# A change to a kernel

A Trainium2 kernel in raw Bass for eight cores. Each change is traced through the code before it is run; then its result is given, and at the end why.

## The inputs

From the reference program:

~~~python
kernel_name = 'mk_seq_postln_d1_jaxref_1024_752de4'
def setup_inputs(seed: int = 0):
    np.random.seed(seed)
    _w = jnp.asarray
    def _L0_attn_setup():
        import jax, jax.numpy as jnp
        import numpy as np
        D_MODEL = 1024
        B, S = (4, 4096)
        def _linear_scan(x_scan, a):
            def combine(l, r):
                al, xl = l
                ar, xr = r
                return (al * ar, ar * xl + xr)
            _, h = jax.lax.associative_scan(combine, (a, x_scan), axis=1)
            return h
        key = jax.random.key(seed)
        ks = jax.random.split(key, 4)
        scale = 1.0 / np.sqrt(D_MODEL)
        return {'x': jax.random.normal(ks[0], (B, S, D_MODEL), dtype=jnp.float32), 'Wg': jax.random.normal(ks[1], (D_MODEL, D_MODEL), dtype=jnp.float32) * scale, 'bg': jnp.zeros((D_MODEL,), dtype=jnp.float32), 'Wv': jax.random.normal(ks[2], (D_MODEL, D_MODEL), dtype=jnp.float32) * scale, 'bv': jnp.zeros((D_MODEL,), dtype=jnp.float32), 'Wd': jax.random.normal(ks[3], (D_MODEL, D_MODEL), dtype=jnp.float32) * scale, 'bd': jnp.ones((D_MODEL,), dtype=jnp.float32)}
    _L0_attn_in = _L0_attn_setup()
    def _L0_ffn_setup():
        import jax, jax.numpy as jnp
        import numpy as np
        DIM = 1024
        def _reference_tuple_inner(x, W_r, W_k, W_v, mu_r, mu_k):
            B, T, C = x.shape
            x_prev = jnp.concatenate([jnp.zeros((B, 1, C), x.dtype), x[:, :-1, :]], axis=1)
            xr = mu_r * x + (1.0 - mu_r) * x_prev
            xk = mu_k * x + (1.0 - mu_k) * x_prev
            r = jax.nn.sigmoid(jnp.einsum('btc,dc->btd', xr, W_r))
            k = jnp.einsum('btc,dc->btd', xk, W_k)
            k_act = jnp.square(jax.nn.relu(k))
            out = r * jnp.einsum('btc,dc->btd', k_act, W_v)
            new_state = x[:, -1, :]
            return (out, new_state)
        key = jax.random.key(seed)
        ks = jax.random.split(key, 6)
        B, T, C = (8, 2048, DIM)
        x = jax.random.normal(ks[0], (B, T, C), dtype=jnp.float32)
        s = 1.0 / np.sqrt(C)
        W_r = jax.random.uniform(ks[1], (C, C), jnp.float32, -s, s)
        W_k = jax.random.uniform(ks[2], (C, C), jnp.float32, -s, s)
        W_v = jax.random.uniform(ks[3], (C, C), jnp.float32, -s, s)
        mu_r = jax.random.uniform(ks[4], (C,), jnp.float32)
        mu_k = jax.random.uniform(ks[5], (C,), jnp.float32)
        return {'x': x, 'W_r': W_r, 'W_k': W_k, 'W_v': W_v, 'mu_r': mu_r, 'mu_k': mu_k}
    _L0_ffn_in = _L0_ffn_setup()
    _d = {
        "L0_attn_x": _L0_attn_in["x"],
        "L0_attn_Wg": _L0_attn_in["Wg"],
        "L0_attn_bg": _L0_attn_in["bg"],
        "L0_attn_Wv": _L0_attn_in["Wv"],
        "L0_attn_bv": _L0_attn_in["bv"],
        "L0_attn_Wd": _L0_attn_in["Wd"],
        "L0_attn_bd": _L0_attn_in["bd"],
        "L0_ffn_W_r": _L0_ffn_in["W_r"],
        "L0_ffn_W_k": _L0_ffn_in["W_k"],
        "L0_ffn_W_v": _L0_ffn_in["W_v"],
        "L0_ffn_mu_r": _L0_ffn_in["mu_r"],
        "L0_ffn_mu_k": _L0_ffn_in["mu_k"],
    }
    _x0 = _d["L0_attn_x"]
    _d["L0_attn_x"] = jax.random.normal(jax.random.fold_in(jax.random.key(seed), 1), (8, 4096, 1024), dtype=_x0.dtype)
    del _x0
    return _d
~~~

## The kernel

This version passes the check below. Parts that the changes do not touch are left out, as marked.

~~~python
import contextlib
import numpy as np
import concourse.bass as bass
import concourse.mybir as mybir
from concourse.bass_utils import run_bass_kernel_spmd
F32 = mybir.dt.float32
BF16 = mybir.dt.bfloat16
AF = mybir.ActivationFunctionType
ALU = mybir.AluOpType
D = 1024
NB = 8
T = 8
N = 512
SEQ = T * N
EPS = 1e-5
LAST = T - 1
H = N // 2
UNITS = [(t, k) for t in range(T) for k in range(NB)]
UIDX = {tk: u for u, tk in enumerate(UNITS)}
NU = len(UNITS)
NSLOT = NU + NB * T
END = NSLOT
STAT_AT = {t: 8 * t + 11 for t in range(T)}
STAT_AT.update({T + t: NU + 8 * t + (11 if t < T - 2 else 10) for t in range(T - 1)})
Q_STATS = {s: q for q, s in STAT_AT.items()}
Q_FIRST = {s + 1: q for q, s in STAT_AT.items()}
Q_SECOND = {s + 2: q for q, s in STAT_AT.items()}
Q_THIRD = {s + 3: q for q, s in STAT_AT.items()}
Q_FOURTH = {s + 4: q for q, s in STAT_AT.items()}
SUM_AT = {}
SQ_AT = {}
# ... lines 32 to 51 left out
MIX_AT = {}
# ... lines 53 to 56 left out
W_AT = {20 + 3 * i: (i // 4, i % 4) for i in range(12)}
ZUSE = {t: (t % 2, t // 2 + 1) for t in range(T)}
def build_nc():
    nc = bass.Bass("TRN2", target_bir_lowering=False)
    xt = nc.dram_tensor("xt", [T, 2, 128, 4 * N], F32, kind="ExternalInput").ap()
    wg_d = nc.dram_tensor("wg", [NB, 128, 1024], F32, kind="ExternalInput").ap()
    wv_d = nc.dram_tensor("wv", [NB, 128, 1024], F32, kind="ExternalInput").ap()
    wd_d = nc.dram_tensor("wd", [NB, 128, 1024], F32, kind="ExternalInput").ap()
    wr_d = nc.dram_tensor("wr", [NB, 128, 1024], F32, kind="ExternalInput").ap()
    wk_d = nc.dram_tensor("wk", [NB, 128, 1024], F32, kind="ExternalInput").ap()
    wo_d = nc.dram_tensor("wvf", [NB, 128, 1024], F32, kind="ExternalInput").ap()
    bpk_d = nc.dram_tensor("bpk", [128, 40], F32, kind="ExternalInput").ap()
    yt = nc.dram_tensor("yt", [T, 128, NB * N], F32, kind="ExternalOutput").ap()
    y1d = nc.dram_tensor("y1d", [128, NB * SEQ], F32, kind="Internal").ap()
    y1d3 = y1d.rearrange("p (k n) -> p k n", k=NB)
    es = contextlib.ExitStack()
    with es:
        def sb(name, shape, dt, stack=es):
            return stack.enter_context(nc.sbuf_tensor(name, shape, dt))
# ... lines 76 to 85 left out
        zs = sb("zs", [128, 4 * N], BF16)
        zq = sb("zq", [128, 4 * N], F32)
        acc = sb("acc", [128, 2 * N], F32)
        zqs = sb("zqs", [128, N], BF16)
        var = sb("var", [128, N], F32)
        bpk = sb("bpk_s", [128, 40], F32)
        ones = sb("ones", [128, 128], BF16)
        carry = sb("carry", [128, NB], F32)
        eps = sb("eps", [128, 1], F32)
        part_a = contextlib.ExitStack()
        wgb = sb("wgb", [128, 8192], BF16, part_a)
        wvb = sb("wvb", [128, 8192], BF16, part_a)
        wdb = sb("wdb", [128, 8192], BF16, part_a)
        xres = sb("xres", [128, 4 * N], F32, part_a)
        sg = sb("sg", [128, 2 * N], F32, part_a)
        aa = sb("aa", [128, 2 * N], F32, part_a)
        part_a.close()
        rb = [sb("r0", [128, NB * N], F32), sb("r1", [128, NB * N], F32)]
        kab = [sb("kab0", [128, NB * N], BF16), sb("kab1", [128, NB * N], BF16)]
# ... lines 105 to 107 left out
        bank = [es.enter_context(nc.psum_tensor(f"b{i}", [128, N], F32)) for i in range(6)]
        psm = es.enter_context(nc.psum_tensor("psm", [128, N], F32))
        psq = es.enter_context(nc.psum_tensor("psq", [128, N], F32))
        def sem(name):
            return es.enter_context(nc.semaphore(name))
# ... lines 113 to 121 left out
        s_yo = [[sem(f"y{i}_out{h}") for h in range(2)] for i in range(2)]
        s_trio, s_grp, s_stat = sem("trio"), sem("grp"), sem("stat")
        s_sg, s_tv, s_sd = sem("sg_done"), sem("tv_done"), sem("sd_done")
        s_msq, s_rs, s_zq = sem("msq"), sem("rs"), sem("zq_done")
        s_rl, s_kab, s_r = sem("rl_done"), sem("kab_done"), sem("r_done")
        s_xs, s_scan, s_var, s_sub, s_app = sem("xs"), sem("scan"), sem("var_done"), sem("sub"), sem("app")
        s_myk, s_myr, s_xk, s_xr, s_om = sem("muy_k"), sem("muy_r"), sem("xk_mix"), sem("xr_mix"), sem("om")
        s_aff, s_car, s_z, s_zs, s_res = sem("aff"), sem("car"), sem("z_add"), sem("zs_done"), sem("res_add")
        s_rend, s_zsv, s_end_st, s_end_sq = sem("res_end"), sem("zs_end"), sem("end_stat"), sem("end_msq")
        s_end_var, s_end_ln, s_end_rs = sem("end_var"), sem("end_ln"), sem("end_rs")
        s_end_sub, s_end_app, s_end_out = sem("end_sub"), sem("end_app"), sem("end_out")
        s_omu, s_zero = sem("omu"), sem("y1_zero")
        s_add1, s_add2, s_add3, s_zqs = sem("sq_add1"), sem("sq_add2"), sem("sq_add3"), sem("zqs_done")
        block = es.enter_context(nc.Block())
        zqb = zq[:, :].bitcast(BF16)
        xf = y1a[:, 0:NB * N]
        y1buf = [y1a, z0]
        xk = [xra, xbf[1]]
        xr = [xbf[0], xrb]
        xin = [xbf[0], xbf[1], xra]
        def blk(t, k):
            return t[:, k * N:(k + 1) * N]
        def ring(t, i, n):
            return t[:, (i % n) * N:(i % n + 1) * N]
        def zcols(q, lo, hi):
            if q >= T:
                return rb[(q - T) % 2][:, lo * N:hi * N]
            return (z0, z1)[ZUSE[q][0]][:, lo * N:hi * N]
        def z3(q, h):
            return zcols(q, 4 * h, 4 * h + 4).rearrange("p (k n) -> p k n", k=4)
        def y1now(t, k):
            return y1buf[t % 2][:, k * (N + 1) + 1:(k + 1) * (N + 1)]
        def half1(k, h):
            first = k * (N + 1) + 1 + h * H
            return y1buf[LAST % 2][:, first:first + H]
        def y1prev(t, k):
            return y1buf[t % 2][:, k * (N + 1):k * (N + 1) + N]
        rend = rb[LAST % 2]
        endv = var
        pm = (psm, bank[(24 * LAST + 32) % 6])
        pq = (psq, bank[(24 * LAST + 33) % 6])
        def cols(h):
            return slice(h * H, (h + 1) * H)
        def half(t, k, h):
            return t[:, k * N + h * H:k * N + (h + 1) * H]
        def halves(t, k, n, h):
            return t[:, k * N:(k + n) * N].rearrange("p (k n) -> p k n", k=n)[:, :, h * H:(h + 1) * H]
        def over4(t):
            return bass.AP(t, 0, [[N, 128], [0, 4], [1, H]])
        mean4 = bass.AP(psm, 0, [[N, 128], [0, 4], [1, N]])
        rstd4 = bass.AP(psq, 0, [[N, 128], [0, 4], [1, N]])
        def wt(w, k, kc):
            return w[:, (k * 8 + kc) * 128:(k * 8 + kc + 1) * 128]
        @block.sync
        def _(sp):
            for k in range(NB):
                sp.dma_start(out=blk(xf, k), in_=xt[0, k // 4][:, (k % 4) * N:(k % 4 + 1) * N]).then_inc(s_xf[k], 16)
            sp.dma_start(out=bpk[:, :], in_=bpk_d).then_inc(s_bpk, 16)
            def load_res(u):
                t, k = UNITS[u]
                sp.wait_ge(s_z, u - 3 if u >= 12 else u - 7)
                sp.dma_start(out=ring(xres, u, 4), in_=xt[t, k // 4][:, (k % 4) * N:(k % 4 + 1) * N]).then_inc(s_xres[u % 4], 16)
            def load_y1(t, k):
                b, n = ZUSE[t]
                sp.wait_ge(s_st[b][k // 4], 16 * n)
                if t == 0:
                    sp.wait_ge(s_zero, 1)
                    sp.dma_start(out=y1now(0, k), in_=y1d3[:, k, 0:N]).then_inc(s_y1[k], 16)
                    return
                b, n = ZUSE[t - 1]
                sp.wait_ge(s_st[b][k // 4], 16 * n)
                if t == 1:
                    sp.wait_ge(s_st[0][0], 16 * ZUSE[6][1])
                    sp.wait_ge(s_st[0][1], 16 * ZUSE[6][1])
                else:
                    sp.wait_ge(s_res, 8 * (t - 2) + k + 1)
                sp.dma_start(out=y1buf[t % 2][:, k * (N + 1):(k + 1) * (N + 1)],
                             in_=y1d3[:, k, t * N - 1:(t + 1) * N]).then_inc(s_y1[k], 16)
            def store(q, h):
                sp.wait_ge(s_app, 2 * q + h + 1)
                if q < T:
                    sp.dma_start(out=y1d3[:, 4 * h:4 * h + 4, q * N:(q + 1) * N],
                                 in_=z3(q, h)).then_inc(s_st[ZUSE[q][0]][h], 16)
                else:
                    sp.dma_start(out=yt[q - T][:, 4 * h * N:(4 * h + 4) * N],
                                 in_=zcols(q, 4 * h, 4 * h + 4)).then_inc(s_yo[(q - T) % 2][h], 16)
            for s in range(END):
                if 8 <= s + 3 < NU:
                    load_res(s + 3)
                if s in Q_THIRD:
                    store(Q_THIRD[s], 0)
                if s in Q_FOURTH:
                    store(Q_FOURTH[s], 1)
                if s == 44:
                    for k in range(NB):
                        load_y1(0, k)
                if s == NU - 1:
                    for k in range(NB):
                        load_y1(1, k)
                if s >= NU + 7:
                    t, j = (s - NU - 7) // 8 + 2, (s - NU - 7) % 8
                    if t < T and j < 3:
                        for k in ((0, 1), (2, 3, 4), (5, 6, 7))[j]:
                            load_y1(t, k)
            yl = yt[LAST].rearrange("p (k n) -> p k n", k=NB)
            for h in range(2):
                for j in range(2):
                    sp.wait_ge(s_end_app, 2 * h + j + 1)
                    sp.dma_start(out=yl[:, 4 * j:4 * j + 4, cols(h)],
                                 in_=halves(rend, 4 * j, 4, h)).then_inc(s_end_out, 16)
            for i in range(2):
                for h in range(2):
                    sp.wait_ge(s_yo[i][h], 16 * (T // 2 - i))
            sp.wait_ge(s_end_out, 64)
        @block.gpsimd
        def _(g):
            def load_x(t, h):
                if t >= 3:
                    last = UIDX[(t - 3, NB - 1)]
                    g.wait_ge(s_trio, 3 * last + 3)
                g.dma_start(out=xin[t % 3][:, 4 * h * N:(4 * h + 4) * N], in_=xt[t, h]).then_inc(s_xbf[t % 3], 16)
            def load_wa(k):
                cols = slice(k * 1024, (k + 1) * 1024)
                g.dma_start(out=wgb[:, cols], in_=wg_d[k]).then_inc(s_wa[k][0], 16)
                g.dma_start(out=wvb[:, cols], in_=wv_d[k]).then_inc(s_wa[k][1], 16)
                g.dma_start(out=wdb[:, cols], in_=wd_d[k]).then_inc(s_wa[k][2], 16)
            load_wa(0)
            g.wait_ge(s_xf[4], 16)
            for k in range(1, 4):
                load_wa(k)
            def affine(u):
                g.wait_ge(s_sd, u + 1)
                g.tensor_scalar(out=ring(aa, u, 2), in0=ring(aa, u, 2), scalar1=0.998, scalar2=0.001,
                                op0=ALU.mult, op1=ALU.add).then_inc(s_aff, 1)
            def z_add(u):
                t, k = UNITS[u]
                g.wait_ge(s_scan, u + 1)
                zb = zcols(t, k, k + 1)
                g.tensor_copy(out=carry[:, k:k + 1], in_=zb[:, N - 1:N]).then_inc(s_car, 1)
                g.wait_ge(s_car, u + 1)
                if t == 0:
                    residual = blk(xf, k)
                else:
                    g.wait_ge(s_xres[u % 4], 16 * (u // 4 - 1))
                    residual = ring(xres, u, 4)
                g.tensor_tensor(out=zb, in0=zb, in1=residual, op=ALU.add).then_inc(s_z, 1)
            def pair_sum(q, k):
                if q < T:
                    g.wait_ge(s_z, UIDX[(q, 4 + k)] + 1)
                else:
                    g.wait_ge(s_res, 8 * (q - T) + 4 + k + 1)
                if q >= 1:
                    g.wait_ge(s_stat, q)
                g.tensor_tensor(out=blk(zs, k), in0=zcols(q, k, k + 1), in1=zcols(q, 4 + k, 5 + k),
                                op=ALU.add).then_inc(s_zs, 1)
            def res_add(t, k):
                g.wait_ge(s_om, 8 * t + k + 1)
                zb = blk(rb[t % 2], k)
                g.tensor_tensor(out=zb, in0=zb, in1=y1now(t, k), op=ALU.add).then_inc(s_res, 1)
            for s in range(END):
                if s < NU:
# ... lines 283 to 298 left out
                if s == 12:
                    g.wait_ge(s_z, 8)
                    g.memset(bass.AP(y1a, 0, [[NB * (N + 1), 128], [N + 1, NB]]), 0.0).then_inc(s_zero, 1)
                if s in W_AT:
                    of, c = W_AT[s]
                    cols_c = slice(c * 2048, (c + 1) * 2048)
                    if of == 0:
                        g.dma_start(out=wrb[:, cols_c].rearrange("p (k n) -> p k n", k=2), in_=wr_d[2 * c:2 * c + 2].rearrange("k p n -> p k n")).then_inc(s_wr, 16)
                    elif of == 1:
                        g.dma_start(out=wob[:, cols_c].rearrange("p (k n) -> p k n", k=2), in_=wo_d[2 * c:2 * c + 2].rearrange("k p n -> p k n")).then_inc(s_wo, 16)
                    else:
                        g.dma_start(out=wkb[:, cols_c].rearrange("p (k n) -> p k n", k=2), in_=wk_d[2 * c:2 * c + 2].rearrange("k p n -> p k n")).then_inc(s_wk, 16)
            def res_half(j):
                h, k = j // 8, j % 8
                g.wait_ge(s_om, 8 * LAST + j + 1)
                zb = half(rend, k, h)
                g.tensor_tensor(out=zb, in0=zb, in1=half1(k, h), op=ALU.add).then_inc(s_res, 1)
            def pair_half(h, k):
                g.wait_ge(s_res, 8 * LAST + 8 * h + 4 + k + 1)
                g.tensor_tensor(out=half(zs, k, h), in0=half(rend, k, h), in1=half(rend, 4 + k, h),
                                op=ALU.add).then_inc(s_zs, 1)
            for h in range(2):
                for k in range(NB - h):
                    res_half(8 * h + k)
                    if h == 1 and 4 <= k < 6:
                        pair_half(h, k - 4)
        @block.scalar
        def _(a):
            a.wait_ge(s_bpk, 16)
            a.wait_ge(s_const, 4)
            def evac(u):
                t, k = UNITS[u]
                b = 3 * (u % 2)
                if u >= 2:
                    a.wait_ge(s_scan, u - 1)
                a.wait_ge(s_trio, 3 * u + 1)
# ... lines 335 to 342 left out
            def square(q, p):
                if q < T:
                    a.wait_ge(s_z, UIDX[(q, 2 * p + 1)] + 1)
                else:
                    a.wait_ge(s_res, 8 * (q - T) + 2 * p + 2)
                if p >= 2:
                    a.wait_ge(s_add1, q + 1)
                elif q >= 1:
                    a.wait_ge(s_zqs, q)
                a.activation(out=zq[:, (p % 2) * 2 * N:(p % 2 + 1) * 2 * N], in_=zcols(q, 2 * p, 2 * p + 2),
                             func=AF.Square).then_inc(s_zq, 1)
            def square_mean(q):
                a.wait_ge(s_stat, q + 1)
                a.activation(out=var[:, :], in_=psm[:, :], func=AF.Square).then_inc(s_msq, 1)
            def rstd(q):
                a.wait_ge(s_var, q + 1)
                a.activation(out=var[:, :], in_=var[:, :], func=AF.Ln, bias=eps[:, 0:1]).then_inc(s_msq, 1)
                a.wait_ge(s_msq, 2 * q + 2)
                a.activation(out=psq[:, :], in_=var[:, :], func=AF.Exp, scale=-0.5).then_inc(s_rs, 1)
            def relu(n):
                t, k = n // 8, n % 8
                gidx = 24 * t + k
                a.wait_ge(s_grp, gidx + 1)
                if n >= 2:
                    a.wait_ge(s_kab, n - 1)
                else:
                    a.wait_ge(s_scan, NU)
                a.activation(out=ring(rl, n, 2), in_=bank[gidx % 6][:, :], func=AF.Relu).then_inc(s_rl, 1)
            def relu_square(n):
                t, k = n // 8, n % 8
                a.wait_ge(s_rl, n + 1)
                if t >= 2:
                    a.wait_ge(s_grp, 24 * (t - 2) + 24)
                a.activation(out=blk(kab[t % 2], k), in_=ring(rl, n, 2), func=AF.Square).then_inc(s_kab, 1)
            def gate(n):
                t, k = n // 8, n % 8
                gidx = 24 * t + 8 + k
                a.wait_ge(s_grp, gidx + 1)
                if t >= 2:
                    a.wait_ge(s_yo[t % 2][k // 4], 16 * (t // 2))
                a.activation(out=blk(rb[t % 2], k), in_=bank[gidx % 6][:, :], func=AF.Sigmoid).then_inc(s_r, 1)
            def muy_k(t, k):
                a.wait_ge(s_y1[k], 16 * (t + 1))
                if t == 1 and k < 2:
                    a.wait_ge(s_xr, 8)
                elif 8 * t + k >= 2:
                    a.wait_ge(s_xk, 8 * t + k - 1)
                a.activation(out=ring(muy, k, 2), in_=y1now(t, k), func=AF.Copy,
                             scale=bpk[:, 32 + k:33 + k]).then_inc(s_myk, 1)
            def muy_r(t, k):
                a.wait_ge(s_y1[k], 16 * (t + 1))
                if t == 0 and k < 2:
                    a.wait_ge(s_xk, 8)
                elif t == 1 and k < 2:
                    a.wait_ge(s_scan, NU)
                else:
                    a.wait_ge(s_xr, 8 * t + k - 1)
                a.activation(out=ring(muy2 if t else muy, k, 2), in_=y1now(t, k), func=AF.Copy,
                             scale=bpk[:, 24 + k:25 + k]).then_inc(s_myr, 1)
            for s in range(END):
                if s in Q_FIRST:
# ... lines 404 to 419 left out
                if NU - 15 <= s < NU - 7:
                    muy_k(0, s - NU + 15)
                if NU - 7 <= s < NU + 1:
                    muy_r(0, s - NU + 7)
                for t, k in MIX_AT.get(s, ()):
                    muy_k(t, k)
                    muy_r(t, k)
                if s in Q_FIRST:
                    rstd(Q_FIRST[s])
            def square_half(h, k, n, added, count):
                a.wait_ge(added, count)
                if h == 0 and k == 0:
                    a.wait_ge(s_stat, 2 * T - 1)
                a.activation(out=halves(zqb, k, n, h), in_=halves(rend, k, n, h), func=AF.Square).then_inc(s_zq, 1)
            def statistics(h):
                a.wait_ge(s_end_st, h + 1)
                a.activation(out=endv[:, cols(h)], in_=pm[h][:, 0:H], func=AF.Square).then_inc(s_end_sq, 1)
                a.wait_ge(s_end_var, h + 1)
                a.activation(out=endv[:, cols(h)], in_=endv[:, cols(h)], func=AF.Ln,
                             bias=eps[:, 0:1]).then_inc(s_end_ln, 1)
                a.wait_ge(s_end_ln, h + 1)
                a.activation(out=pq[h][:, 0:H], in_=endv[:, cols(h)], func=AF.Exp,
                             scale=-0.5).then_inc(s_end_rs, 1)
            for k in range(0, NB, 2):
                square_half(0, k, 2, s_res, 8 * LAST + k + 2)
            statistics(0)
            for k in range(0, 6, 2):
                square_half(1, k, 2, s_res, 8 * LAST + 8 + k + 2)
            square_half(1, 6, 1, s_res, 8 * LAST + 8 + 7)
            square_half(1, 7, 1, s_rend, 1)
            statistics(1)
        @block.vector
        def _(v):
            v.memset(ones[:, :], 1.0 / D).then_inc(s_const, 1)
            v.memset(zs[:, 0:N], 0.0).then_inc(s_const, 1)
            v.memset(carry[:, :], 0.0).then_inc(s_const, 1)
            v.memset(eps[:, :], EPS).then_inc(s_const, 1)
            for k in range(NB):
                v.wait_ge(s_xf[k], 16)
                v.tensor_copy(out=blk(xbf[0], k), in_=blk(xf, k)).then_inc(s_xc, 1)
            v.wait_ge(s_bpk, 16)
            v.wait_ge(s_const, 4)
            v.tensor_scalar(out=omu[:, :], in0=bpk[:, 24:40], scalar1=-1.0, scalar2=1.0,
                            op0=ALU.mult, op1=ALU.add).then_inc(s_omu, 1)
            v.wait_ge(s_omu, 1)
            def product(u):
                b = 3 * (u % 2)
                v.wait_ge(s_sg, u + 1)
                v.wait_ge(s_tv, u + 1)
                v.tensor_tensor(out=ring(sg, u, 2), in0=ring(sg, u, 2), in1=bank[b + 1][:, :],
                                op=ALU.mult).then_inc(s_xs, 1)
            def scan(u):
                t, k = UNITS[u]
                v.wait_ge(s_aff, u + 1)
                v.wait_ge(s_xs, u + 1)
                if t >= 1:
                    v.wait_ge(s_car, UIDX[(t - 1, k)] + 1)
                b, n = ZUSE[t]
                if n >= 2:
                    v.wait_ge(s_st[b][k // 4], 16 * (n - 1))
                v.tensor_tensor_scan(out=zcols(t, k, k + 1), data0=ring(aa, u, 2), data1=ring(sg, u, 2),
                                     initial=carry[:, k:k + 1], op0=ALU.mult, op1=ALU.add).then_inc(s_scan, 1)
            def variance(q):
                v.wait_ge(s_msq, 2 * q + 1)
                v.tensor_tensor(out=var[:, :], in0=psq[:, :], in1=var[:, :],
                                op=ALU.subtract).then_inc(s_var, 1)
            def centre(q, h):
                v.wait_ge(s_zs, 4 * q + 4)
                v.wait_ge(s_zq, 4 * q + 4)
                v.tensor_tensor(out=z3(q, h), in0=z3(q, h), in1=mean4, op=ALU.subtract).then_inc(s_sub, 1)
            def scale(q, h):
                v.wait_ge(s_rs, q + 1)
                v.wait_ge(s_sub, 2 * q + h + 1)
                v.tensor_tensor(out=z3(q, h), in0=z3(q, h), in1=rstd4, op=ALU.mult).then_inc(s_app, 1)
            def add_first(q):
                v.wait_ge(s_zq, 4 * q + 2)
                v.tensor_tensor(out=acc[:, :], in0=zq[:, 0:2 * N], in1=zq[:, 2 * N:4 * N],
                                op=ALU.add).then_inc(s_add1, 1)
            def add_second(q):
                v.wait_ge(s_zq, 4 * q + 4)
                v.tensor_tensor(out=zq[:, 0:2 * N], in0=zq[:, 0:2 * N], in1=zq[:, 2 * N:4 * N],
                                op=ALU.add).then_inc(s_add2, 1)
            def add_third(q):
                v.wait_ge(s_add2, q + 1)
                v.tensor_tensor(out=acc[:, :], in0=acc[:, :], in1=zq[:, 0:2 * N], op=ALU.add).then_inc(s_add3, 1)
                v.wait_ge(s_add3, q + 1)
                if q >= 1:
                    v.wait_ge(s_stat, q)
                v.tensor_tensor(out=zqs[:, :], in0=acc[:, 0:N], in1=acc[:, N:2 * N],
                                op=ALU.add).then_inc(s_zqs, 1)
            def mix_k(t, k):
                v.wait_ge(s_myk, 8 * t + k + 1)
                if t == 0:
                    v.wait_ge(s_zero, 1)
                if t < 2:
                    v.wait_ge(s_trio, 3 * UIDX[((5, 7)[t], NB - 1)] + 3)
                else:
                    v.wait_ge(s_grp, 24 * (t - 2) + 8)
                v.scalar_tensor_tensor(out=blk(xk[t % 2], k), in0=y1prev(t, k), scalar=omu[:, 8 + k:9 + k],
                                       in1=ring(muy, k, 2), op0=ALU.mult, op1=ALU.add).then_inc(s_xk, 1)
            def mix_r(t, k):
                v.wait_ge(s_myr, 8 * t + k + 1)
                if t == 0:
                    v.wait_ge(s_trio, 3 * UIDX[(6, NB - 1)] + 3)
                elif t == 1:
                    v.wait_ge(s_z, NU)
                else:
                    v.wait_ge(s_grp, 24 * (t - 2) + 16)
                v.scalar_tensor_tensor(out=blk(xr[t % 2], k), in0=y1prev(t, k), scalar=omu[:, k:k + 1],
                                       in1=ring(muy2 if t else muy, k, 2), op0=ALU.mult,
                                       op1=ALU.add).then_inc(s_xr, 1)
            def gated(t, k):
                gidx = 24 * t + 16 + k
                v.wait_ge(s_r, 8 * t + k + 1)
                v.wait_ge(s_grp, gidx + 1)
                zb = blk(rb[t % 2], k)
                v.tensor_tensor(out=zb, in0=zb, in1=bank[gidx % 6][:, :], op=ALU.mult).then_inc(s_om, 1)
            for s in range(END):
                if s in ADD1_AT and s < NU + 8:
# ... lines 539 to 569 left out
                if NU - 7 <= s < NU + 1:
                    mix_r(0, s - NU + 7)
                for t, k in MIX_AT.get(s, ()):
                    mix_k(t, k)
                    mix_r(t, k)
            def gated_half(j):
                h, k = j // 8, j % 8
                v.wait_ge(s_r, 8 * LAST + k + 1)
                v.wait_ge(s_grp, 24 * LAST + 16 + j + 1)
                zb = half(rend, k, h)
                v.tensor_tensor(out=zb, in0=zb, in1=bank[(24 * LAST + 16 + j) % 6][:, 0:H],
                                op=ALU.mult).then_inc(s_om, 1)
            def variance_half(h):
                v.wait_ge(s_end_sq, h + 1)
                v.tensor_tensor(out=endv[:, cols(h)], in0=pq[h][:, 0:H], in1=endv[:, cols(h)],
                                op=ALU.subtract).then_inc(s_end_var, 1)
            def centre_half(h, j):
                zb = halves(rend, 4 * j, 4, h)
                v.tensor_tensor(out=zb, in0=zb, in1=over4(pm[h]), op=ALU.subtract).then_inc(s_end_sub, 1)
            def scale_half(h, j):
                v.wait_ge(s_end_rs, h + 1)
                v.wait_ge(s_end_sub, 2 * h + j + 1)
                zb = halves(rend, 4 * j, 4, h)
                v.tensor_tensor(out=zb, in0=zb, in1=over4(pq[h]), op=ALU.mult).then_inc(s_end_app, 1)
            def pair_first(k):
                v.wait_ge(s_res, 8 * LAST + 4 + k + 1)
                if k == 0:
                    v.wait_ge(s_stat, 2 * T - 1)
                v.tensor_tensor(out=half(zs, k, 0), in0=half(rend, k, 0), in1=half(rend, 4 + k, 0),
                                op=ALU.add).then_inc(s_zsv, 1)
            for j in range(6):
                gated_half(j)
            for j in range(6, 10):
                gated_half(j)
                pair_first(j - 6)
            gated_half(10)
            variance_half(0)
            gated_half(11)
            centre_half(0, 0)
            gated_half(12)
            centre_half(0, 1)
            gated_half(13)
            scale_half(0, 0)
            gated_half(14)
            gated_half(15)
            v.wait_ge(s_om, 8 * LAST + 16)
            v.tensor_tensor(out=half(rend, 7, 1), in0=half(rend, 7, 1), in1=half1(7, 1),
                            op=ALU.add).then_inc(s_rend, 1)
            v.wait_ge(s_res, 8 * LAST + 15)
            v.tensor_tensor(out=half(zs, 2, 1), in0=half(rend, 2, 1), in1=half(rend, 6, 1),
                            op=ALU.add).then_inc(s_zsv, 1)
            v.wait_ge(s_rend, 1)
            v.tensor_tensor(out=half(zs, 3, 1), in0=half(rend, 3, 1), in1=half(rend, 7, 1),
                            op=ALU.add).then_inc(s_zsv, 1)
            scale_half(0, 1)
            variance_half(1)
            centre_half(1, 0)
            centre_half(1, 1)
            scale_half(1, 0)
            scale_half(1, 1)
        @block.tensor
        def _(p):
            p.wait_ge(s_const, 4)
            for _ in range(36):
                p.matmul(out=psm[:, :], lhsT=ones[:, :], rhs=zs[:, 0:N], start=True, stop=True)
            def trio(u):
                t, k = UNITS[u]
                b = 3 * (u % 2)
                if u == 0:
# ... lines 639 to 659 left out
            def group(t, i):
# ... lines 661 to 663 left out
                if old < 0:
                    u = NU - 2 + gidx // 3
                    p.wait_ge((s_sg, s_xs, s_sd)[gidx % 3], u + 1)
                else:
                    p.wait_ge((s_rl, s_r, s_om)[old % 24 // 8], 8 * (old // 24) + old % 8 + 1)
                w = (wkb, wrb, wob)[kind]
                rhs = (xk[t % 2], xr[t % 2], kab[t % 2])[kind]
# ... lines 671 to 682 left out
            def stats(q):
                if q >= 1:
                    p.wait_ge(s_app, 2 * q)
                for k in range(4):
                    p.wait_ge(s_zs, 4 * q + k + 1)
                    p.matmul(out=psm[:, :], lhsT=ones[:, :], rhs=blk(zs, k), start=(k == 0), stop=(k == 3))
                p.wait_ge(s_zqs, q + 1)
                p.matmul(out=psq[:, :], lhsT=ones[:, :], rhs=zqs[:, :], start=True, stop=True).then_inc(s_stat, 1)
            for s in range(END):
# ... lines 692 to 700 left out
            def out_half(j):
                h, k = j // 8, j % 8
                gidx = 24 * LAST + 16 + j
                if j < 6:
                    p.wait_ge(s_r, 8 * LAST + j + 3)
                else:
                    p.wait_ge(s_om, 8 * LAST + j - 5)
                for kc in range(NB):
                    if j == 0:
                        p.wait_ge(s_kab, 8 * LAST + kc + 1)
                    mm = p.matmul(out=bank[gidx % 6][:, 0:H], lhsT=wt(wob, k, kc), rhs=half(kab[LAST % 2], kc, h),
                                  start=(kc == 0), stop=(kc == NB - 1))
                mm.then_inc(s_grp, 1)
            def stat_half(h):
                if h == 0:
                    p.wait_ge(s_app, 2 * (2 * T - 1))
                else:
                    p.wait_ge(s_om, 8 * LAST + 12)
                sums = 4 * (2 * T - 1)
                for k in range(NB - 2 * h):
                    p.wait_ge(s_zq, sums + 4 * h + k // 2 + 1)
                    p.matmul(out=pq[h][:, 0:H], lhsT=ones[:, :], rhs=half(zqb, k, h), start=(k == 0),
                             stop=(k == NB - 1))
                for k in range(4):
                    if h == 0:
                        p.wait_ge(s_zsv, k + 1)
                    elif k < 2:
                        p.wait_ge(s_zs, sums + k + 1)
                    else:
                        p.wait_ge(s_zsv, 4 + k - 1)
                    mm = p.matmul(out=pm[h][:, 0:H], lhsT=ones[:, :], rhs=half(zs, k, h), start=(k == 0),
                                  stop=(k == 3))
                for k in range(NB - 2 * h, NB):
                    p.wait_ge(s_zq, sums + 4 + k - 2)
                    mm = p.matmul(out=pq[h][:, 0:H], lhsT=ones[:, :], rhs=half(zqb, k, h), start=False,
                                  stop=(k == NB - 1))
                mm.then_inc(s_end_st, 1)
            for j in range(11):
                out_half(j)
# ... lines 740 to 744 left out
def slab_lin(w):
    return np.ascontiguousarray(
        np.asarray(w, np.float32).reshape(8, 128, 8, 128)
        .transpose(2, 1, 0, 3).reshape(NB, 128, 1024))
def kernel(L0_attn_x, L0_attn_Wg, L0_attn_bg, L0_attn_Wv, L0_attn_bv, L0_attn_Wd,
           L0_attn_bd, L0_ffn_W_r, L0_ffn_W_k, L0_ffn_W_v, L0_ffn_mu_r, L0_ffn_mu_k):
    x = np.asarray(L0_attn_x, dtype=np.float32)
    B = x.shape[0]
# ... lines 753 to 765 left out
    in_maps = []
    for b in range(B):
        m = dict(shared)
        m["xt"] = np.ascontiguousarray(
            x[b].reshape(T, N, 2, 4, 128).transpose(0, 2, 4, 3, 1)).reshape(T, 2, 128, 4 * N)
        in_maps.append(m)
    res = run_bass_kernel_spmd(nc, in_maps, core_ids=list(range(B)))
    out = np.empty((B, SEQ, D), dtype=np.float32)
    for b in range(B):
        out[b] = np.asarray(res.results[b]["yt"]).reshape(T, 128, NB, N).transpose(0, 3, 2, 1).reshape(SEQ, D)
    return out
~~~

## The check

Each version is built for the chip and then run in the instruction-level simulator with its race detector on. The run must end, and the outputs must be finite and agree with the reference within bounds. A version can fail by a data race, a semaphore race, a deadlock, NaN or inf, wrong values, a read of memory that it has not written, or a refusal by the build. The simulator fills memory that was never written with NaN and refuses most reads of bytes that still belong to an earlier tile.

## Change 1, to the kernel above

~~~diff
--- before.py
+++ after.py
@@ -92,6 +92,7 @@
         ones = sb("ones", [128, 128], BF16)
         carry = sb("carry", [128, NB], F32)
         eps = sb("eps", [128, 1], F32)
+        warm = sb("warm", [128, 1], F32)
         part_a = contextlib.ExitStack()
         wgb = sb("wgb", [128, 8192], BF16, part_a)
         wvb = sb("wvb", [128, 8192], BF16, part_a)
@@ -130,6 +131,8 @@
         s_rend, s_zsv, s_end_st, s_end_sq = sem("res_end"), sem("zs_end"), sem("end_stat"), sem("end_msq")
         s_end_var, s_end_ln, s_end_rs = sem("end_var"), sem("end_ln"), sem("end_rs")
         s_end_sub, s_end_app, s_end_out = sem("end_sub"), sem("end_app"), sem("end_out")
+        s_end_mc, s_end_rc = sem("end_mean_copy"), sem("end_rs_copy")
+        s_end_subg, s_end_appg, s_end_outg = sem("end_sub_g"), sem("end_app_g"), sem("end_out_g")
         s_omu, s_zero = sem("omu"), sem("y1_zero")
         s_add1, s_add2, s_add3, s_zqs = sem("sq_add1"), sem("sq_add2"), sem("sq_add3"), sem("zqs_done")
         block = es.enter_context(nc.Block())
@@ -166,8 +169,14 @@
             return t[:, k * N + h * H:k * N + (h + 1) * H]
         def halves(t, k, n, h):
             return t[:, k * N:(k + n) * N].rearrange("p (k n) -> p k n", k=n)[:, :, h * H:(h + 1) * H]
-        def over4(t):
-            return bass.AP(t, 0, [[N, 128], [0, 4], [1, H]])
+        def rhalf(k, n, h):
+            return rend[:, h * 4 * N + k * H:h * 4 * N + (k + n) * H]
+        def rblocks(k, n, h):
+            return rhalf(k, n, h).rearrange("p (k n) -> p k n", k=n)
+        def over(t, n):
+            return bass.AP(t, 0, [[N, 128], [0, n], [1, H]])
+        def over_acc(first, n):
+            return bass.AP(acc, first, [[2 * N, 128], [0, n], [1, H]])
         mean4 = bass.AP(psm, 0, [[N, 128], [0, 4], [1, N]])
         rstd4 = bass.AP(psq, 0, [[N, 128], [0, 4], [1, N]])
         def wt(w, k, kc):
@@ -223,16 +232,21 @@
                     if t < T and j < 3:
                         for k in ((0, 1), (2, 3, 4), (5, 6, 7))[j]:
                             load_y1(t, k)
-            yl = yt[LAST].rearrange("p (k n) -> p k n", k=NB)
-            for h in range(2):
-                for j in range(2):
-                    sp.wait_ge(s_end_app, 2 * h + j + 1)
-                    sp.dma_start(out=yl[:, 4 * j:4 * j + 4, cols(h)],
-                                 in_=halves(rend, 4 * j, 4, h)).then_inc(s_end_out, 16)
+            def store_end(h, lo, hi, count):
+                first = h * 4 * N + lo * H
+                sp.wait_ge(s_end_app, count)
+                sp.dma_start(out=yt[LAST][:, first:first + (hi - lo) * H],
+                             in_=rhalf(lo, hi - lo, h)).then_inc(s_end_out, 16)
+            store_end(0, 0, 2, 1)
+            store_end(0, 2, 4, 2)
+            store_end(0, 4, 6, 3)
+            store_end(1, 0, 2, 4)
+            store_end(1, 2, 5, 5)
             for i in range(2):
                 for h in range(2):
                     sp.wait_ge(s_yo[i][h], 16 * (T // 2 - i))
-            sp.wait_ge(s_end_out, 64)
+            sp.wait_ge(s_end_out, 5 * 16)
+            sp.wait_ge(s_end_outg, 2 * 16)
         @block.gpsimd
         def _(g):
             def load_x(t, h):
@@ -311,17 +325,28 @@
             def res_half(j):
                 h, k = j // 8, j % 8
                 g.wait_ge(s_om, 8 * LAST + j + 1)
-                zb = half(rend, k, h)
-                g.tensor_tensor(out=zb, in0=zb, in1=half1(k, h), op=ALU.add).then_inc(s_res, 1)
+                g.tensor_tensor(out=rhalf(k, 1, h), in0=rhalf(k, 1, h), in1=half1(k, h),
+                                op=ALU.add).then_inc(s_res, 1)
             def pair_half(h, k):
                 g.wait_ge(s_res, 8 * LAST + 8 * h + 4 + k + 1)
-                g.tensor_tensor(out=half(zs, k, h), in0=half(rend, k, h), in1=half(rend, 4 + k, h),
+                g.tensor_tensor(out=half(zs, k, h), in0=rhalf(k, 1, h), in1=rhalf(4 + k, 1, h),
                                 op=ALU.add).then_inc(s_zs, 1)
+            def apply_pool(h, lo, n):
+                g.wait_ge(s_end_st, h + 1)
+                g.wait_ge(s_end_mc, h + 1)
+                g.tensor_tensor(out=rblocks(lo, n, h), in0=rblocks(lo, n, h), in1=over_acc(h * H, n),
+                                op=ALU.subtract).then_inc(s_end_subg, 1)
+                g.wait_ge(s_end_rc, h + 1)
+                g.wait_ge(s_end_subg, h + 1)
+                g.tensor_tensor(out=rblocks(lo, n, h), in0=rblocks(lo, n, h), in1=over_acc(N + h * H, n),
+                                op=ALU.mult).then_inc(s_end_appg, 1)
             for h in range(2):
                 for k in range(NB - h):
                     res_half(8 * h + k)
-                    if h == 1 and 4 <= k < 6:
+                    if h == 1 and 4 <= k:
                         pair_half(h, k - 4)
+            apply_pool(0, 6, 2)
+            apply_pool(1, 5, 3)
         @block.scalar
         def _(a):
             a.wait_ge(s_bpk, 16)
@@ -378,6 +403,13 @@
                 t, k = n // 8, n % 8
                 gidx = 24 * t + 8 + k
                 a.wait_ge(s_grp, gidx + 1)
+                if t == LAST:
+                    a.wait_ge(s_yo[t % 2][0], 16 * (t // 2))
+                    a.wait_ge(s_yo[t % 2][1], 16 * (t // 2))
+                    a.activation(out=rend[:, :].rearrange("p (h k n) -> p h k n", h=2, k=NB)[:, :, k, :],
+                                 in_=bank[gidx % 6][:, :].rearrange("p (h n) -> p h n", h=2),
+                                 func=AF.Sigmoid).then_inc(s_r, 1)
+                    return
                 if t >= 2:
                     a.wait_ge(s_yo[t % 2][k // 4], 16 * (t // 2))
                 a.activation(out=blk(rb[t % 2], k), in_=bank[gidx % 6][:, :], func=AF.Sigmoid).then_inc(s_r, 1)
@@ -426,20 +458,26 @@
                     muy_r(t, k)
                 if s in Q_FIRST:
                     rstd(Q_FIRST[s])
+            a.activation(out=warm[:, :], in_=eps[:, :], func=AF.Ln)
             def square_half(h, k, n, added, count):
                 a.wait_ge(added, count)
                 if h == 0 and k == 0:
                     a.wait_ge(s_stat, 2 * T - 1)
-                a.activation(out=halves(zqb, k, n, h), in_=halves(rend, k, n, h), func=AF.Square).then_inc(s_zq, 1)
+                a.activation(out=halves(zqb, k, n, h), in_=rblocks(k, n, h), func=AF.Square).then_inc(s_zq, 1)
             def statistics(h):
                 a.wait_ge(s_end_st, h + 1)
                 a.activation(out=endv[:, cols(h)], in_=pm[h][:, 0:H], func=AF.Square).then_inc(s_end_sq, 1)
+                if h == 0:
+                    a.wait_ge(s_zqs, 2 * T - 1)
+                a.activation(out=acc[:, h * H:(h + 1) * H], in_=pm[h][:, 0:H], func=AF.Copy).then_inc(s_end_mc, 1)
                 a.wait_ge(s_end_var, h + 1)
                 a.activation(out=endv[:, cols(h)], in_=endv[:, cols(h)], func=AF.Ln,
                              bias=eps[:, 0:1]).then_inc(s_end_ln, 1)
                 a.wait_ge(s_end_ln, h + 1)
                 a.activation(out=pq[h][:, 0:H], in_=endv[:, cols(h)], func=AF.Exp,
                              scale=-0.5).then_inc(s_end_rs, 1)
+                a.activation(out=acc[:, N + h * H:N + (h + 1) * H], in_=endv[:, cols(h)], func=AF.Exp,
+                             scale=-0.5).then_inc(s_end_rc, 1)
             for k in range(0, NB, 2):
                 square_half(0, k, 2, s_res, 8 * LAST + k + 2)
             statistics(0)
@@ -448,6 +486,10 @@
             square_half(1, 6, 1, s_res, 8 * LAST + 8 + 7)
             square_half(1, 7, 1, s_rend, 1)
             statistics(1)
+            for h, lo in ((0, 6), (1, 5)):
+                a.wait_ge(s_end_appg, h + 1)
+                a.dma_start(out=yt[LAST][:, h * 4 * N + lo * H:(h + 1) * 4 * N],
+                            in_=rhalf(lo, NB - lo, h)).then_inc(s_end_outg, 16)
         @block.vector
         def _(v):
             v.memset(ones[:, :], 1.0 / D).then_inc(s_const, 1)
@@ -576,26 +618,26 @@
                 h, k = j // 8, j % 8
                 v.wait_ge(s_r, 8 * LAST + k + 1)
                 v.wait_ge(s_grp, 24 * LAST + 16 + j + 1)
-                zb = half(rend, k, h)
-                v.tensor_tensor(out=zb, in0=zb, in1=bank[(24 * LAST + 16 + j) % 6][:, 0:H],
+                v.tensor_tensor(out=rhalf(k, 1, h), in0=rhalf(k, 1, h), in1=bank[(24 * LAST + 16 + j) % 6][:, 0:H],
                                 op=ALU.mult).then_inc(s_om, 1)
             def variance_half(h):
                 v.wait_ge(s_end_sq, h + 1)
                 v.tensor_tensor(out=endv[:, cols(h)], in0=pq[h][:, 0:H], in1=endv[:, cols(h)],
                                 op=ALU.subtract).then_inc(s_end_var, 1)
-            def centre_half(h, j):
-                zb = halves(rend, 4 * j, 4, h)
-                v.tensor_tensor(out=zb, in0=zb, in1=over4(pm[h]), op=ALU.subtract).then_inc(s_end_sub, 1)
-            def scale_half(h, j):
+            def centre_half(h, lo, n):
+                v.wait_ge(s_end_mc, h + 1)
+                v.tensor_tensor(out=rblocks(lo, n, h), in0=rblocks(lo, n, h), in1=over(pm[h], n),
+                                op=ALU.subtract).then_inc(s_end_sub, 1)
+            def scale_half(h, lo, n, count):
                 v.wait_ge(s_end_rs, h + 1)
-                v.wait_ge(s_end_sub, 2 * h + j + 1)
-                zb = halves(rend, 4 * j, 4, h)
-                v.tensor_tensor(out=zb, in0=zb, in1=over4(pq[h]), op=ALU.mult).then_inc(s_end_app, 1)
+                v.wait_ge(s_end_sub, count)
+                v.tensor_tensor(out=rblocks(lo, n, h), in0=rblocks(lo, n, h), in1=over(pq[h], n),
+                                op=ALU.mult).then_inc(s_end_app, 1)
             def pair_first(k):
                 v.wait_ge(s_res, 8 * LAST + 4 + k + 1)
                 if k == 0:
                     v.wait_ge(s_stat, 2 * T - 1)
-                v.tensor_tensor(out=half(zs, k, 0), in0=half(rend, k, 0), in1=half(rend, 4 + k, 0),
+                v.tensor_tensor(out=half(zs, k, 0), in0=rhalf(k, 1, 0), in1=rhalf(4 + k, 1, 0),
                                 op=ALU.add).then_inc(s_zsv, 1)
             for j in range(6):
                 gated_half(j)
@@ -605,28 +647,28 @@
             gated_half(10)
             variance_half(0)
             gated_half(11)
-            centre_half(0, 0)
+            centre_half(0, 0, 2)
             gated_half(12)
-            centre_half(0, 1)
+            centre_half(0, 2, 2)
             gated_half(13)
-            scale_half(0, 0)
+            scale_half(0, 0, 2, 1)
             gated_half(14)
             gated_half(15)
             v.wait_ge(s_om, 8 * LAST + 16)
-            v.tensor_tensor(out=half(rend, 7, 1), in0=half(rend, 7, 1), in1=half1(7, 1),
+            v.tensor_tensor(out=rhalf(7, 1, 1), in0=rhalf(7, 1, 1), in1=half1(7, 1),
                             op=ALU.add).then_inc(s_rend, 1)
-            v.wait_ge(s_res, 8 * LAST + 15)
-            v.tensor_tensor(out=half(zs, 2, 1), in0=half(rend, 2, 1), in1=half(rend, 6, 1),
+            v.wait_ge(s_rend, 1)
+            v.wait_ge(s_res, 8 * LAST + 8 + 4)
+            v.tensor_tensor(out=half(zs, 3, 1), in0=rhalf(3, 1, 1), in1=rhalf(7, 1, 1),
                             op=ALU.add).then_inc(s_zsv, 1)
-            v.wait_ge(s_rend, 1)
-            v.tensor_tensor(out=half(zs, 3, 1), in0=half(rend, 3, 1), in1=half(rend, 7, 1),
-                            op=ALU.add).then_inc(s_zsv, 1)
-            scale_half(0, 1)
+            scale_half(0, 2, 2, 2)
             variance_half(1)
-            centre_half(1, 0)
-            centre_half(1, 1)
-            scale_half(1, 0)
-            scale_half(1, 1)
+            centre_half(1, 0, 2)
+            centre_half(0, 4, 2)
+            centre_half(1, 2, 3)
+            scale_half(0, 4, 2, 4)
+            scale_half(1, 0, 2, 3)
+            scale_half(1, 2, 3, 5)
         @block.tensor
         def _(p):
             p.wait_ge(s_const, 4)
@@ -724,10 +766,10 @@
                 for k in range(4):
                     if h == 0:
                         p.wait_ge(s_zsv, k + 1)
-                    elif k < 2:
+                    elif k < 3:
                         p.wait_ge(s_zs, sums + k + 1)
                     else:
-                        p.wait_ge(s_zsv, 4 + k - 1)
+                        p.wait_ge(s_zsv, 5)
                     mm = p.matmul(out=pm[h][:, 0:H], lhsT=ones[:, :], rhs=half(zs, k, h), start=(k == 0),
                                   stop=(k == 3))
                 for k in range(NB - 2 * h, NB):
@@ -772,5 +814,7 @@
     res = run_bass_kernel_spmd(nc, in_maps, core_ids=list(range(B)))
     out = np.empty((B, SEQ, D), dtype=np.float32)
     for b in range(B):
-        out[b] = np.asarray(res.results[b]["yt"]).reshape(T, 128, NB, N).transpose(0, 3, 2, 1).reshape(SEQ, D)
+        y = np.asarray(res.results[b]["yt"])
+        out[b, :LAST * N] = y[:LAST].reshape(LAST, 128, NB, N).transpose(0, 3, 2, 1).reshape(LAST * N, D)
+        out[b, LAST * N:] = y[LAST].reshape(128, 2, NB, H).transpose(1, 3, 2, 0).reshape(N, D)
     return out
~~~

### Trace

1. The hunks, in order.
 - `warm`, a [128, 1] F32 tensor, is added before `part_a`.
 - Five semaphores are added: `s_end_mc`, `s_end_rc`, `s_end_subg`, `s_end_appg`, `s_end_outg`.
 - `over4` gives way to `rhalf`, `rblocks`, `over`, `over_acc`. `rend` (`rb[1]`) becomes half-major: block k of half h starts at 2048h + 256k.
 - SP: four end stores become five contiguous ones, and the final waits change.
 - GpSimd: the res/pair views change, a third `pair_half` is added, and `apply_pool` works on blocks 6–7 of half 0 and 5–7 of half 1.
 - ScalarE: `gate` at t=7 writes the new layout; `warm` Ln; mean and rstd copies into `acc`; two DMAs.
 - VectorE: new views, block counts and order; one pair sum moves to GpSimd.
 - TensorE: `stat_half(1)` waits change.
 - Host: the last tile gets its own unpacking.

2. Space for `warm`. Ten lines are left out before `zs` and three after `kab`, so the total can only be estimated.
 - Named tensors outside `part_a`: three BF16 x buffers 24576; y1a, z0, z1 49248; zs, zq, acc, zqs, var 19456; bpk, ones, carry, eps, omu 516; three weights 49152; muy 4096. That makes 147044.
 - `part_a` holds 49152 + 8192 + 4096 + 4096 = 65536. The later rb, kab, rl, muy2 and xrb would also make 65536.
 - The sum is 212580 if the unseen lines are as inferred. The Trainium skill's SBUF page gives about 208 KiB usable, 212992 bytes. Four bytes, or 32 if padded, fit in the remaining few hundred. `warm` also sits before both uses of the shared region, so their overlap is unaltered.
 - Semaphores: the declarations and the lists used come to roughly 105, plus five, against the 256 on the core, of which some are reserved.

3. `gate` at t=7. Writing block k touches columns 256k and 2048+256k, so block 0 now overlaps old blocks 0 and 4 of tile 5. Could the tile 5 store still be reading? Both `s_yo[1][0]` and `s_yo[1][1]` are awaited at 16·3 = 48: tiles 1, 3, 5. Each store follows `s_app`, hence the last write of that half.
 - Could the earlier wait on half 1 deadlock? `STAT_AT[13]` = 64+40+11 = 115, so the stores are issued at SP slots 118 and 119, after `rstd(13)` at ScalarE slot 116. The `gate` call site is left out, but tile 7's SP loads (slots 111 to 118) wait only on `s_res` up to 48 and on z stores, never on a tile 7 gate. Tile 7 gates need `s_grp` 177 and up, past all of tile 6. No cycle shows.
 - Shapes: output [128, 2, 256] with steps 2048 and 1; input `bank` viewed as [128, 2, 256]. They agree, and ScalarE may read PSUM.

4. Does every later toucher use the new layout? `gated_half`, `res_half`, `pair_half`, `pair_first`, `square_half`, centre, scale and the stores all go through `rhalf` or `rblocks`. `square_half(0,0,2)` reads [128,2,256] and writes `halves(zqb,0,2,0)`, also [128,2,256]; `square_half(1,7,1)` has n=1 on both sides. q stops at 14, so `zcols` never addresses tile 7.

5. Pair sums of half 1. GpSimd k runs 0..6, so `4 <= k` fires at 4, 5, 6: pairs 0, 1, 2.
 - `pair_half(1,2)` waits `s_res` 56+8+7 = 71, which `res_half(14)` supplies. `s_zs` reaches 61, 62, 63, and TensorE waits 60+k+1 for k<3.
 - VectorE writes pair 3 after `s_rend` 1 (block 7) and `s_res` 68, which is `res_half(11)`, block 3. `s_zsv` goes 4 to 5; TensorE waits 5.
 - Could pair 2 overwrite `zs` under `stats(14)`? `res_half(14)` waits `s_om` 71. VectorE makes that increment after `pair_first(0)`, which waited `s_stat` 15. Ordered.

6. `acc` as a copy buffer. Who used it last? `add_third(14)` reads it and increments `s_zqs` to 15; `statistics(0)` waits `s_zqs` 2T−1 = 15 before its first write. Half 1 comes later on the same ScalarE queue. Columns: mean 0–255 and 256–511, rstd 512–767 and 768–1023. `over_acc(h*H, n)` and `over_acc(N + h*H, n)` match, with partition step 2N = 1024, the row of `acc`. GpSimd reading half 0 while ScalarE writes half 1 touches disjoint columns.

7. PSUM collisions. The PSUM page says that two engines in one bank and quadrant collide, reads against reads included. ScalarE now reads `pm[h]` twice. Could `centre_half`, released by `s_end_sq` through `variance_half`, read `pm[0]` during the copy? It first waits `s_end_mc` h+1, set by the copy itself.
 - `variance_half` reads `pq[h]`: psq, or bank 201%6 = 3; the copy reads psm or bank 200%6 = 2. Different banks.
 - Exp into `pq[h]` waits `s_end_var`; scale waits `s_end_rs`. The second Exp writes SBUF only.
 - `stat_half(1)` writes banks 2 and 3 after `s_om` 68, that is `gated_half(11)`, their last user. GpSimd operands (`rend`, `acc`) are all SBUF.

8. VectorE counts. `s_end_sub`: (0,0)→1, (0,2)→2, (1,0)→3, (0,4)→4, (1,2)→5. Scale waits: (0,0)≥1, (0,2)≥2, (0,4)≥4, (1,0)≥3, (1,2)≥5; each covers its own centre. `s_end_app`: (0,0)→1, (0,2)→2, (0,4)→3, (1,0)→4, (1,2)→5, and the `store_end` counts 1 to 5 come in that order.

9. `apply_pool`. Are other readers of blocks 6–7 of half 0 finished? It waits `s_end_st` 1, raised after TensorE consumed every half 0 square and pair sum; half 1 is alike with `s_end_st` 2, which also covers VectorE's add into block 7 through `s_rend` and the squares. The multiply waits its own `s_end_subg` 1, then 2, and `s_end_rc`. VectorE holds blocks 0–5 and 0–4, so no block has two owners.

10. Progress at the tail. VectorE `centre_half(0,0,2)` needs `s_end_mc` 1; that copy precedes ScalarE's wait on `s_end_var`, already met by `variance_half(0)`. `variance_half(1)` needs `s_end_st` 2, hence `s_zs` 63, `s_zsv` 5 and `s_zq` 69 (60+4+3+1+1); what these need of VectorE is all produced before VectorE stops there. GpSimd reaches `apply_pool` only after its last pair sum. The order of the last `out_half` and `stat_half` calls is left out and not altered.

11. Outputs. Half 0: columns 0–512, 512–1024, 1024–1536 by SP, 1536–2048 by ScalarE. Half 1: 2048–2560, 2560–3328 by SP, 3328–4096 by ScalarE. No gap, no overlap. ScalarE's DMAs wait `s_end_appg` 1 and 2, and a DMA from ACT is an HWDGE issue in the DMA page. Final waits of 80 and 32 equal five and two increments of 16. The host turns (128, 2, 8, 256) into (h, n, k, p): row 256h+n, column 128k+p. Correct.

12. `warm`: Ln of `eps` = 1e-5, finite; `eps` is ordered by `s_const` 4; nothing reads `warm`.

13. No fault was found. The riskiest new access is ScalarE's copy of `pm[h]` beside VectorE's centring of the same bank, closed by `v.wait_ge(s_end_mc, h + 1)`; next is the gate overwriting both halves of tile 5, closed by the two `s_yo` waits. The remaining doubt is the space estimate and the unseen lines. The forecast is a pass.

Verdict before the run: it passes the check (chance of passing: 90 in 100).

### Result

The version passed the check. It also gave the right result on a Trainium2 chip.

## Why change 1 passed

A near version failed with a data race:

~~~text
RaceCondition: Single-core race (core 0)
READ(r1) without proper synchronization with prior op WRITE(r1) which is Pool instruction #375, but this READ is only synchronized with Pool instructions through #371.
Prior Instruction I-1315 :  PL TensorTensor out=[dt.float32@r1_set+2816:[[4096, 128], [1, 256]]] in=[dt.float32@r1_set+2816:[[4096, 128], [1, 256]], dt.float32@z0_set+1796:[[4104, 128], [1, 256]]] op=AluOpType.add  update:S[res_add]++1
Current Instruction I-4520 : DVE TensorTensor out=[dt.bfloat16@zs_set+1792:[[2048, 128], [1, 256]]] in=[dt.float32@r1_set+2816:[[4096, 128], [1, 256]], dt.float32@r1_set+3840:[[4096, 128], [1, 256]]] op=AluOpType.add  update:S[zs_end]++1
~~~

From that version to this one:

~~~diff
--- before.py
+++ after.py
@@ -659,4 +659,5 @@
                             op=ALU.add).then_inc(s_rend, 1)
             v.wait_ge(s_rend, 1)
+            v.wait_ge(s_res, 8 * LAST + 8 + 4)
             v.tensor_tensor(out=half(zs, 3, 1), in0=rhalf(3, 1, 1), in1=rhalf(7, 1, 1),
                             op=ALU.add).then_inc(s_zsv, 1)
~~~

The easiest place to break was the VectorE pair sum of half 1, which reads `rhalf(3, 1, 1)` and `rhalf(7, 1, 1)`. Block 7 gets its residual from VectorE itself, covered by `v.wait_ge(s_rend, 1)`. Block 3 gets its residual from Pool in `res_half(11)`, which raises `s_res` to 56+11+1 = 68. Only `v.wait_ge(s_res, 8 * LAST + 8 + 4)`, that is 68, orders that write before the read.

The near version lacks exactly this line. Its message names a Pool add on `r1_set+2816` = 2048+3·256, block 3 of half 1, and a DVE read of `+2816` and `+3840` (block 7) into `zs`. VectorE's last earlier `s_res` wait was 64, in `pair_first(3)`, met by `res_half(7)`. `res_half(11)` is the fourth Pool add after that one, as #375 is the fourth after #371.

In the kernel before the change, `v.wait_ge(s_res, 8 * LAST + 15)`, for the pair sum now moved to Pool, covered block 3 as well. Removing it required the new wait.

The deciding rule, that engines are ordered only through semaphores, is in the Trainium skill, and the message applies it. The near version on a chip: not run.

The trace in hindsight. Step 5 decided it: it found that VectorE reads pair 3 only after `s_rend` 1 and `s_res` 68, and named `res_half(11)` as the supplier. That is the very wait the near version lacks.

One small slip, step 3: "tile 7's SP loads (slots 111 to 118)". With `j < 3` they are issued at 111 to 113 only; the argument is unaffected.

Step 2 (space and semaphore totals) rests on left-out lines, as does step 3's `gate` call site and step 10's order of `out_half` and `stat_half`. The pass settles that the version builds, ends and shows no race in the simulator; the chip's result was also right.

To carry over. When a pair sum moves to another engine and its wait goes with it, check which later read on the old engine relied on that same wait for a different block, and recount the semaphore value that read needs.
